# A change to a kernel

A Trainium2 kernel in raw Bass. Each change is traced through the code before it is run; then its result is given, and at the end why.

## The inputs

From the reference program:

~~~python
kernel_name = 'mk_recurrent_d1_jaxref_r4_5720d6'
~~~

The reference program's inputs, by name, type and shape:

~~~text
L0_attn_x: float32 [2, 2048, 256]
L0_attn_Ws: float32 [16, 256]
L0_attn_bs: float32 [16]
L0_attn_Wi: float32 [16, 256]
L0_attn_bi: float32 [16]
L0_attn_Wo: float32 [256, 16]
L0_attn_bo: float32 [256]
L0_attn_Wg: float32 [256, 256]
L0_attn_bg: float32 [256]
L0_attn_ln_w: float32 [256]
L0_attn_ln_b: float32 [256]
L0_attn_A: float32 [16, 16]
L0_ffn_input_ids: int32 [2, 128]
L0_ffn_gate_w: float32 [16, 256]
L0_ffn_gate_b: float32 [16]
L0_ffn_w13: float32 [16, 256, 256]
L0_ffn_w2: float32 [16, 256, 128]
L0_ffn_w13_s: float32 [256, 256]
L0_ffn_w2_s: float32 [256, 128]
~~~

## The kernel

This version passes the check below. Parts that the changes do not touch are left out, as marked.

~~~python
import concourse.bass as bass
from concourse import mybir
from contextlib import ExitStack
import numpy as np
class Counter:
    def __init__(self, handle, unit=1):
        self.handle, self.unit, self.value = handle, unit, 0
    def give(self):
        self.value += self.unit
        return self, self.value
class Queue:
    def __init__(self, counter):
        self.steps, self.counter = [], counter
    def do(self, make, *marks, counter=None, quiet=False):
        mark = None if quiet else (counter or self.counter).give()
        self.steps.append((make, marks, mark))
        return mark
    def emit(self, engine):
        reached = {}
        for make, marks, mark in self.steps:
# ... lines 21 to 25 left out
            if mark is not None:
                instruction.then_inc(mark[0].handle, mark[0].unit)
def recurrent_gated_moe(nc: bass.Bass, x, w13t, w2t, router_wt, router_b, gate_wt, gate_b_row, state_wt, input_wt,
                        state_b, input_b, rec_at, out_wt, out_b_row, ln_w, ln_b, out, x_parts_dram, y_dram, ys_dram):
    f32, f16, bf16, i32, u32 = (mybir.dt.float32, mybir.dt.float16, mybir.dt.bfloat16, mybir.dt.int32,
                                mybir.dt.uint32)
    ALU, ACT, AX = mybir.AluOpType, mybir.ActivationFunctionType, mybir.AxisListType
    P = 128
    T, D = x.shape
    KD = D // P
    NT = T // P
    E = router_wt.shape[2]
    N = rec_at.shape[0]
    F = w2t.shape[0]
    TOPK = 4
    ROUTE_SCALE = 2.5
    EPS = 1e-5
    BT = 4
    NB = NT // BT
    BW = BT * P
    G = P // N
# ... lines 47 to 49 left out
    XS, WS = 16.0, 64.0
    DESCALE = 1.0 / (XS * WS)
    NBLK = T * TOPK // P + E
# ... lines 53 to 58 stand in the diff
        def sb(name, shape, dt=f32):
            return ctx.enter_context(nc.sbuf_tensor(name, shape, dt))
        def sem(name, unit=1):
            return Counter(ctx.enter_context(nc.semaphore(name)), unit)
        x_sb = sb("x_sb", [P, NT, D])
# ... lines 64 to 77 stand in the diff
        newton = sb("newton", [P, 2, NT])
        rstd2 = sb("rstd2", [P, 2, NT])
# ... lines 80 to 82 left out
        before_h = sb("before_h", [P, P], f16)
        ones_h = sb("ones_h", [P, P], f16)
# ... lines 85 to 88 left out
        lnb_sb = sb("lnb_sb", [P, KD])
        router_f = sb("router_f", [P, KD, E])
        router_p = sb("router_p", [P, 2, KD, E], f16)
        router_bias = sb("router_bias", [P, E])
# ... lines 93 to 95 left out
        state_bias = sb("state_bias", [P, 1])
        rec_bd = sb("rec_bd", [P, P])
        bias_rows = sb("bias_rows", [3, 2, D], bf16)
# ... lines 99 to 106 left out
        token_of = sb("token_of", [P, NBLK], u32)
        row_of = sb("row_of", [P, NBLK], u32)
# ... lines 109 to 117 stand in the diff
            at[0] += width
# ... lines 119 to 147 stand in the diff
        nblk_f = scratch_of(1)
# ... lines 149 to 163 stand in the diff
        sh_y = xn_f[:, :, :].rearrange("p (s b) d -> p s b d", s=2)
        PW = 2 * 2 * D
# ... lines 166 to 170 left out
        XG_RING, YS_RING = 6, 4
# ... lines 172 to 178 left out
        FIN_RING = 8
        fin_ring = w_all[:, :, :].rearrange("p e w -> p (e w)")[:, 0:FIN_RING * 2 * (TOPK + 1) * D].bitcast(f32)\
            .rearrange("p (r k d) -> p r k d", r=FIN_RING, k=TOPK + 1)
        bank = [ctx.enter_context(nc.psum_tensor(f"bank{i}", [P, 512], f32)) for i in range(8)]
        s_pe, s_act, s_dve, s_pool = sem("pe_done"), sem("act_done"), sem("dve_done"), sem("pool_done")
        pe, act, dve, pool, sync = Queue(s_pe), Queue(s_act), Queue(s_dve), Queue(s_pool), Queue(None)
        def load(dst, src, name, *marks, queue=None):
            return (queue or sync).do(lambda e: e.dma_start(dst, src), *marks, counter=sem(name, 16))
        XL = 4
        x_view = x.rearrange("(n p) d -> p n d", p=P)
        x_in = [load(x_sb[:, n:n + XL, :], x_view[:, n:n + XL, :], f"x_in{n}") for n in range(0, NT, XL)]
        router_in = load(router_f[:, :, :], router_wt, "router_in", queue=act)
# ... lines 191 to 203 stand in the diff
        z = [pool.do(lambda e, t=t: e.memset(t, 0.0)) for t in
             (ident_h[:, :], ident_f[:, :], shift_f[:, :], rec_bd[:, :], state_pad[:, :, :, :])]
# ... lines 206 to 209 left out
        ones_ready = [pool.do(lambda e, t=t: e.memset(t, 1.0)) for t in
                      (ones_col[:, :], ones_row3[:, :], ones_h[:, :], before_h[:, :], tri_h[:, :, :])]
        before_ready = pool.do(lambda e: e.affine_select(out=before_h[:, :], in_=before_h[:, :], compare_op=ALU.is_gt,
                                                         fill=0.0, base=0, pattern=[[1, P]], channel_multiplier=-1),
                               ones_ready[3])
        for j, cmp in enumerate((ALU.is_ge, ALU.is_gt)):
            tri_ready = pool.do(lambda e, j=j, cmp=cmp: e.affine_select(
# ... lines 217 to 228 stand in the diff
                             counter=s_bd)
# ... lines 230 to 265 stand in the diff
            rstd_ready.append(dve.do(lambda e: e.tensor_tensor(rstd2[:, :, r], rstd2[:, :, r], newton[:, :, r], ALU.mult), y))
        TP = [bank[0], bank[1]]
        tp = {"n": 0, "free": [(), ()]}
        def transposed(src_of, dst, ready, engine, *extra):
# ... lines 270 to 274 left out
            view = tb.rearrange("p (k t) -> p k t", k=KD) if len(dst.shape) == 3 else tb
            copy = (lambda e: e.activation(dst, view, ACT.Copy)) if engine is act else (lambda e: e.tensor_copy(dst, view))
            ev = engine.do(copy, t, *extra)
# ... lines 278 to 308 stand in the diff
                    rt = pe.do(lambda e, n=n, j=j, pa=pa, pw=pw, k=k:
# ... lines 310 to 326 stand in the diff
        ysh_view = ys_dram.rearrange("(n p) d -> p n d", p=P)
        def shared_up(b):
            for half, bk in ((0, SG), (1, SU)):
                steps = [(k, px, pw) for k in range(KD) for px, pw in SPLIT3]
                for j, (k, px, pw) in enumerate(steps):
                    m = pe.do(lambda e, half=half, bk=bk, j=j, k=k, px=px, pw=pw:
                              e.matmul(bk[:, :], w_shared[:, pw * WG + (2 * k + half) * F:pw * WG + (2 * k + half + 1) * F],
# ... lines 334 to 340 stand in the diff
            shared["h"] = (hh, pool.do(lambda e: e.tensor_tensor(sh_parts[:, 1, :], sh_h, sh_parts[:, 0, :], ALU.subtract),
                                       hh))
        def shared_down(b):
            frees = []
            for half, bk in ((0, SG), (1, SU)):
                for i2 in range(2):
                    i = half * 2 + i2
                    for j, (ph, pw) in enumerate(SPLIT3):
                        m = pe.do(lambda e, i=i, i2=i2, j=j, ph=ph, pw=pw, bk=bk:
                                  e.matmul(bk[:, i2 * D:(i2 + 1) * D], sh_parts[:, ph, i * P:(i + 1) * P],
                                           w_shared[:, 2 * WG + pw * W2:2 * WG + (pw + 1) * W2], start=j == 0,
                                           stop=j == 2), *shared["h"], quiet=not (i2 == 1 and j == 2))
# ... lines 353 to 398 stand in the diff
            m = dve.do(lambda e: e.tensor_copy(nblk_f[0:E, :], count_i[0:E, 1:2]), m)
            nb = dve.do(lambda e: e.tensor_copy(nblk_h[0:E, :], nblk_f[0:E, 0:1].to_broadcast([E, P])), m)
            pe.do(lambda e: e.matmul(SMALL[:, 32:32 + E], nblk_h[0:E, :], tri_h[:, 1, :], start=True, stop=True), nb,
                  tri_ready, quiet=True)
# ... lines 403 to 422 stand in the diff
            a = dve.do(lambda e: e.tensor_scalar(part_i[:, 0, :], slot_i, P - 1, None, ALU.bitwise_and), m)
# ... lines 424 to 450 stand in the diff
                                                            None, ALU.min), R["eb"])
        def route_weights():
# ... lines 453 to 455 left out
            m = dve.do(lambda e: e.tensor_tensor(topk_w[:, :, :], topk_w[:, :, :],
                                                 norm[:, :, None].to_broadcast([P, NT, TOPK]), ALU.mult), m)
            R["weights"] = dve.do(lambda e: e.tensor_scalar(topk_w[:, :, :], topk_w[:, :, :], ROUTE_SCALE / WS, None,
# ... lines 459 to 464 stand in the diff
                                                  state_sum[:, :, None, :].to_broadcast([P, KD, G, N])), ssum)
            for k in range(KD):
                sw = dve.do(lambda e, k=k: e.tensor_scalar(state_w[:, k, :], state_sum[:, k, :], lnw_sb[:, k:k + 1], WS,
                                                           ALU.mult, ALU.mult), ssum, lnw_in)
            hi = dve.do(lambda e: e.tensor_copy(state_pad[:, 0, :, MID:P], state_w[:, :, :]), sw, z[4])
            R["state_w"] = dve.do(lambda e: e.tensor_tensor(state_pad[:, 1, :, MID:P], state_w[:, :, :],
# ... lines 471 to 485 stand in the diff
            s_br = sem("bias_rows_in", 16)
            for j in range(3):
                part = dve.do(lambda e, j=j: e.tensor_copy(bias_part[:, j, :, :], bias_f[:, :, :]), b1, last)
                if j < 2:
                    last = dve.do(lambda e, j=j: e.tensor_tensor(bias_f[:, :, :], bias_f[:, :, :], bias_part[:, j, :, :],
                                                                 ALU.subtract), part)
                R["bias_rows"] = sync.do(lambda e, j=j: e.dma_start(bias_rows[j:j + 1, :, :], bias_part[:, j, :, :]), part,
                                         counter=s_br)
            for k in range(KD):
                gw = dve.do(lambda e, k=k: e.tensor_scalar(gate_f[:, k, :], gate_f[:, k, :], lnw_sb[:, k:k + 1], WS,
                                                           ALU.mult, ALU.mult), mm, lnw_in)
            hi = dve.do(lambda e: e.tensor_copy(gate_p[:, 0, :, :], gate_f[:, :, :]), gw)
# ... lines 498 to 504 stand in the diff
            for i in range(BT):
                Z["zn"] = dve.do(lambda e, n=b * BT + i, i=i: e.tensor_scalar(
# ... lines 507 to 519 left out
        def z_input(b):
            ready, Z["ev"] = tuple(Z["ev"][-2:]), []
            Z["ready"] = ready
            steps = [(k, pz, pw) for k in range(KD) for pz, pw in SPLIT3]
            for j, (k, pz, pw) in enumerate(steps):
# ... lines 525 to 531 stand in the diff
                steps = [(k, pz, pw) for k in range(KD) for pz, pw in SPLIT3]
# ... lines 533 to 540 stand in the diff
            gs = act.do(lambda e: e.activation(mix_sb[:, n:n + 2, :].rearrange("p n d -> p (n d)"), GATE[:, :],
                                               ACT.Tanh, scale=0.5 * DESCALE), gm, R["weights"])
# ... lines 543 to 547 left out
        SP = [bank[6], bank[7]]
# ... lines 549 to 579 left out
        s_xg = [sem(f"x_gathered{i}", 16) for i in range(XG_RING)]
        s_ys = [sem(f"y_scattered{i}", 16) for i in range(YS_RING)]
        M = {"gathered": {}, "xg_read": {}, "xT": {}, "gu": {}, "gu_free": {}, "h": {}, "ht_free": (), "yp_free": (),
# ... lines 583 to 707 left out
        def out_weights():
            outw_in = sync.do(lambda e: e.dma_start(zn_f[:, 1, :], out_wt), *Z["f"], counter=sem("outw_in", 16))
# ... lines 710 to 713 left out
            s_ow = sem("outw_placed", 16)
# ... lines 715 to 721 left out
        def out_mix(n):
# ... lines 723 to 736 left out
            O["free"][n % 2] = (a,)
            O["mix", n] = dve.do(lambda e, n=n: e.scalar_tensor_tensor(
# ... lines 739 to 763 stand in the diff
        for b in range(NB):
            side += [(z_norm, b), (z_hi, b), (z_lo, b), (z_transpose, b, 0), (z_transpose, b, 1), (z_input, b),
# ... lines 766 to 795 left out
        s_yin = [sem(f"y_in{i}", 16) for i in range(FIN_RING)]
        y_view = y_dram[0:T * TOPK, :].rearrange("(n p k) d -> p n k d", p=P, k=TOPK)
        s_out = [sem(f"out_stored{i}", 16) for i in range(FIN_RING)]
# ... lines 799 to 844 left out
def kernel(**inputs):
# ... lines 846 to 848 left out
    P = 128
    B, S, D = a["L0_attn_x"].shape
# ... lines 851 to 878 left out
    tokens, topk = B * S, 4
# ... lines 880 to 885 left out
~~~

## The check

Each version is built for the chip and then run in the instruction-level simulator with its race detector on. The run must end, and the outputs must be finite and agree with the reference within bounds. A version can fail by a data race, a semaphore race, a deadlock, NaN or inf, wrong values, a read of memory that it has not written, or a refusal by the build. The simulator fills memory that was never written with NaN and refuses most reads of bytes that still belong to an earlier tile.

## Change 1, to the kernel above

~~~diff
--- before.py
+++ after.py
@@ -53,6 +53,7 @@
     NPAIR = NBLK // 2
     WG, W2 = KD * 2 * F, D
     WE = 2 * WG + 2 * W2
+    STAGES = 4
     SPLIT3 = ((0, 0), (0, 1), (1, 0))
     ctx = ExitStack()
     with ctx:
@@ -64,14 +65,13 @@
         mix_sb = sb("mix_sb", [P, NT, D])
         w_all = sb("w_all", [P, E, WE], f16)
         w_shared = sb("w_shared", [P, WE], f16)
-        w_stage = sb("w_stage", [P, 2, WG + W2])
+        w_stage = sb("w_stage", [P, STAGES, WG + W2])
         xT = sb("xT", [P, 2, KD, T], f16)
         xn_f = sb("xn_f", [P, BT, D])
         xn_parts = sb("xn_parts", [P, 2, BT, 2, D], f16)
         zn_f = sb("zn_f", [P, BT, D])
         zn_parts = sb("zn_parts", [P, BT, 2, D], f16)
         zT = sb("zT", [P, 2, KD, BW], f16)
-        stats = sb("stats", [P, 6])
         mean_var = sb("mean_var", [P, NT, 2])
         var2 = sb("var2", [P, 2, NT])
         root2 = sb("root2", [P, 2, NT])
@@ -109,9 +109,8 @@
         expert_of = sb("expert_of", [1, NBLK], i32)
         hT_sb = sb("hT_sb", [P, 2, 2, 2, P], f16)
         h_parts = sb("h_parts", [P, 2, 2, 2, F], f16)
-        iota_lo = sb("iota_lo", [P, P])
-        iota_blk = sb("iota_blk", [P, NBLK])
-        pad_row = sb("pad_row", [P, NBLK])
+        iota_lo = sb("iota_lo", [P, P], f16)
+        iota_blk = sb("iota_blk", [P, NBLK], f16)
         scratch, at = mix_sb[:, :, :].rearrange("p n d -> p (n d)"), [0]
         def scratch_of(width, pattern=None, dt=f32, rows=P, **dims):
             v = scratch[0:rows, at[0]:at[0] + width]
@@ -119,29 +118,25 @@
             assert at[0] <= NT * D
             v = v if dt is f32 else v.bitcast(dt)
             return v.rearrange(pattern, **dims) if pattern else v
-        bias_in = scratch_of(2 * D, "p (b d) -> p b d", rows=1, b=2)
-        bias_f = scratch_of(2 * D, "p (b d) -> p b d", rows=1, b=2)
-        bias_part = scratch_of(3 * D, "p (j b d) -> p j b d", dt=bf16, rows=1, j=3, b=2)
-        gate_f = scratch_of(KD * D, "p (k d) -> p k d", k=KD)
-        state_f = scratch_of(2 * KD * N, "p (i k n) -> p i k n", i=2, k=KD)
-        state_sum = scratch_of(KD * N, "p (k n) -> p k n", k=KD)
-        state_rep = scratch_of(KD * G * N, "p (k g n) -> p k g n", k=KD, g=G)
-        state_w = scratch_of(KD * N, "p (k n) -> p k n", k=KD)
-        set_up_size = at[0]
         scores = scratch_of(NT * E, "p (n e) -> p n e", e=E)
+        idx_h = scratch_of(NT * TOPK // 2, "p (n k) -> p n k", dt=f16, k=TOPK)
+        chosen = scratch_of(TOPK * NT * E // 2, "p (n k e) -> p n k e", dt=f16, k=TOPK, e=E)
+        chosen_any = scratch_of(NT * E // 2, "p (n e) -> p n e", dt=f16, e=E)
+        chosen_2 = scratch_of(BT * E, "p (n k e) -> p n k e", dt=f16, n=BT, k=2)
+        chosen_batch = scratch_of(E // 2, dt=f16)
+        chosen_before = scratch_of((NB + 1) * E // 2, "p (b e) -> p b e", dt=f16, e=E)
+        slot_e = scratch_of(NT * E, "p (n e) -> p n e", e=E)
+        picked_at = at[0]
         biased = scratch_of(NT * E, "p (n e) -> p n e", e=E)
         top8 = scratch_of(NT * 8, "p (n e) -> p n e", e=8)
         idx8 = scratch_of(NT * 8, "p (n e) -> p n e", dt=u32, e=8)
-        idx_f = scratch_of(NT * TOPK, "p (n k) -> p n k", k=TOPK)
-        chosen = scratch_of(TOPK * NT * E // 2, "p (k n e) -> p k n e", dt=f16, k=TOPK, e=E)
-        chosen_any = scratch_of(NT * E // 2, "p (n e) -> p n e", dt=f16, e=E)
-        slot_e = scratch_of(NT * E, "p (n e) -> p n e", e=E)
-        picked = scratch_of(NT * E, "p (n e) -> p n e", e=E)
+        at[0] = picked_at
+        picked = scratch_of(NT * TOPK * E, "p (n k e) -> p n k e", k=TOPK, e=E)
         slot_f = scratch_of(NT * TOPK, "p (n k) -> p n k", k=TOPK)
         slot_i = scratch_of(NT * TOPK, dt=i32)
         part_i = scratch_of(2 * NT * TOPK, "p (i n) -> p i n", dt=i32, i=2)
         slot_lo = scratch_of(NT * TOPK, "p (n k) -> p n k", k=TOPK)
-        slot_hi = scratch_of(NT * TOPK, "p (n k) -> p n k", k=TOPK)
+        slot_hi = scratch_of(NT * TOPK // 2, "p (n k) -> p n k", dt=f16, k=TOPK)
         entry = scratch_of(NT * TOPK, "p (n k) -> p n k", k=TOPK)
         norm = scratch_of(NT)
         count_i = scratch_of(2, dt=i32)
@@ -149,15 +144,30 @@
         nblk_h = scratch_of(P // 2, dt=f16)
         blk_end = scratch_of(1)
         blk_start = scratch_of(E)
-        at[0] = 0
         ended = scratch_of(NBLK)
+        pad_row = scratch_of(NBLK)
+        stats = scratch_of(NT * 6, "p (n i) -> p n i", i=6)
         empty = scratch_of(NBLK)
         rows_f = scratch_of(NBLK)
         rows_i = scratch_of(NBLK, dt=i32)
-        LO_RING = 4
-        lo_hot = scratch_of(LO_RING * P, "p (r s) -> p r s", r=LO_RING)
-        hi_hot = scratch_of(LO_RING * NBLK, "p (r s) -> p r s", r=LO_RING)
-        assert at[0] <= set_up_size
+        HOT_RING = 2
+        lo_hot = scratch_of(HOT_RING * TOPK * P // 2, "p (r k s) -> p r k s", dt=f16, r=HOT_RING, k=TOPK)
+        hi_hot = scratch_of(HOT_RING * TOPK * NBLK // 2, "p (r k s) -> p r k s", dt=f16, r=HOT_RING, k=TOPK)
+        stage = [w_stage[:, i, :] for i in range(STAGES)]
+        stages, used = w_stage[:, :, :].rearrange("p s w -> p (s w)"), [0]
+        def stage_of(width, pattern=None, **dims):
+            v = stages[:, used[0]:used[0] + width]
+            used[0] += width
+            assert used[0] <= STAGES * (WG + W2)
+            return v.rearrange(pattern, **dims) if pattern else v
+        gate_f = stage_of(KD * D, "p (k d) -> p k d", k=KD)
+        state_f = stage_of(2 * KD * N, "p (i k n) -> p i k n", i=2, k=KD)
+        state_rep = stage_of(KD * G * N, "p (k g n) -> p k g n", k=KD, g=G)
+        state_sum = stage_of(KD * N, "p (k n) -> p k n", k=KD)
+        state_w = stage_of(KD * N, "p (k n) -> p k n", k=KD)
+        bias_in = stage_of(2 * D, "p (b d) -> p b d", b=2)[0:1]
+        bias_f = stage_of(2 * D, "p (b d) -> p b d", b=2)[0:1]
+        bias_part = stage_of(3 * D)[0:1].bitcast(bf16).rearrange("p (j b d) -> p j b d", j=3, b=2)
         sh_silu = xn_parts[:, 0, 0:2, :, :].rearrange("p b i d -> p (b i d)").bitcast(f32)
         sh_h = xn_parts[:, 0, 2:4, :, :].rearrange("p b i d -> p (b i d)").bitcast(f32)
         sh_parts = xn_parts[:, 1, 0:2, :, :].rearrange("p b i d -> p b (i d)")
@@ -191,13 +201,8 @@
         rb_in = load(router_bias[:, :], router_b.broadcast_to([P, E]), "rb_in", queue=act)
         lnw_in = load(lnw_sb[:, :], ln_w, "lnw_in", queue=act)
         lnb_in = load(lnb_sb[:, :], ln_b, "lnb_in", queue=act)
-        gate_in = load(gate_f[:, :, :], gate_wt, "gate_in", queue=act)
-        state_in = load(state_f[:, 0, :, :], state_wt, "state_in", queue=act)
-        input_in = load(state_f[:, 1, :, :], input_wt, "input_in", queue=act)
         sb_in = load(sbias[:, 0:1], state_b, "sb_in", queue=act)
         ib_in = load(sbias[:, 1:2], input_b, "ib_in", queue=act)
-        gb_in = load(bias_in[:, 0, :], gate_b_row, "gb_in", queue=act)
-        ob_in = load(bias_in[:, 1, :], out_b_row, "ob_in", queue=act)
         def diagonal(t, fill_base, zeroed, width=P):
             return pool.do(lambda e: e.affine_select(out=t, in_=t, compare_op=ALU.not_equal, fill=1.0, base=fill_base,
                                                      pattern=[[-1, width]], channel_multiplier=1), zeroed)
@@ -217,12 +222,15 @@
                 out=tri_h[:, j, :], in_=tri_h[:, j, :], compare_op=cmp, fill=0.0, base=0, pattern=[[1, E]],
                 channel_multiplier=-1), ones_ready[4])
         iota_e = iota_blk[:, 0:E]
+        ROW_SHIFT, ROW_BASE = 13, 127 << 10
         def iota(t, pattern, base, step):
             return pool.do(lambda e: e.iota(t, pattern=pattern, base=base, channel_multiplier=step,
                                             allow_small_or_imprecise_dtypes=True))
         iotas = [iota(iota_lo[:, :], [[1, P]], 0, 0), iota(iota_blk[:, :], [[1, NBLK]], 0, 0),
-                 iota(entry[:, :, :], [[P * TOPK, NT], [1, TOPK]], 1, TOPK),
-                 iota(pad_row[:, :], [[P, NBLK]], T * TOPK + 1, 1)]
+                 iota(entry[:, :, :].bitcast(i32), [[P * TOPK, NT], [1, TOPK]], ROW_BASE, TOPK),
+                 iota(pad_row[:, :], [[P, NBLK]], T * TOPK + ROW_BASE, 1)]
+        entry_ready = dve.do(lambda e: e.tensor_scalar(entry[:, :, :].bitcast(i32), entry[:, :, :].bitcast(i32), ROW_SHIFT,
+                                                       None, ALU.logical_shift_left), iotas[2])
         s_bd = sem("rec_in", 16)
         for g in range(G):
             rec_in = sync.do(lambda e, g=g: e.dma_start(rec_bd[g * N:(g + 1) * N, g * N:(g + 1) * N], rec_at), z[3],
@@ -230,36 +238,44 @@
         r_hi = dve.do(lambda e: e.tensor_scalar(router_p[:, 0, :, :], router_f[:, :, :], WS, None, ALU.mult), router_in)
         r_lo = dve.do(lambda e: e.scalar_tensor_tensor(out=router_p[:, 1, :, :], in0=router_f[:, :, :], scalar=WS,
                                                        in1=router_p[:, 0, :, :], op0=ALU.mult, op1=ALU.subtract), r_hi)
-        stage_free, w_ready = [(), ()], {}
-        def prepare_weights(n, e_idx):
+        stage_free, w_ready, staged = [()] * STAGES, {}, {}
+        s_w13 = [sem(f"w13_in{i}", 16) for i in range(STAGES)]
+        s_w2 = [sem(f"w2_in{i}", 16) for i in range(STAGES)]
+        ORDER_E = (E, *range(E))
+        def load_weights(n):
+            e_idx, i = ORDER_E[n], n % STAGES
+            staged[n] = (
+                sync.do(lambda q: q.dma_start(stage[i][:, 0:WG], w13t[:, e_idx, :]), *stage_free[i], counter=s_w13[i]),
+                sync.do(lambda q: q.dma_start(stage[i][:, WG:WG + W2], w2t[:, e_idx, :]), *stage_free[i], counter=s_w2[i]))
+        def split_weights(n):
+            e_idx, st = ORDER_E[n], stage[n % STAGES]
             dst = w_shared[:, :] if e_idx == E else w_all[:, e_idx, :]
-            st = w_stage[:, n % 2, :]
-            a = sync.do(lambda q: q.dma_start(st[:, 0:WG], w13t[:, e_idx, :]), *stage_free[n % 2], counter=s_w13[n % 2])
-            b = sync.do(lambda q: q.dma_start(st[:, WG:WG + W2], w2t[:, e_idx, :]), *stage_free[n % 2], counter=s_w2[n % 2])
-            cols = [(dst[:, 0:WG], dst[:, WG:2 * WG], st[:, 0:WG], a),
-                    (dst[:, 2 * WG:2 * WG + W2], dst[:, 2 * WG + W2:WE], st[:, WG:WG + W2], b)]
             marks = []
-            for hi, lo, src, mark in cols:
-                h = act.do(lambda q, hi=hi, src=src: q.activation(hi, src, ACT.Copy, scale=WS), mark)
-                marks.append(dve.do(lambda q, hi=hi, lo=lo, src=src: q.scalar_tensor_tensor(
-                    out=lo, in0=src, scalar=WS, in1=hi, op0=ALU.mult, op1=ALU.subtract), h))
-            stage_free[n % 2] = tuple(marks)
-            w_ready[e_idx] = tuple(marks)
-        s_w13 = [sem(f"w13_in{i}", 16) for i in range(2)]
-        s_w2 = [sem(f"w2_in{i}", 16) for i in range(2)]
-        SB = NT // 4
-        rstd_ready = []
+            for hi, lo, src in ((dst[:, 0:WG], dst[:, WG:2 * WG], st[:, 0:WG]),
+                                (dst[:, 2 * WG:2 * WG + W2], dst[:, 2 * WG + W2:WE], st[:, WG:WG + W2])):
+                w = act.do(lambda q, src=src: q.activation(src, src, ACT.Copy, scale=WS), *staged[n])
+                h = act.do(lambda q, hi=hi, src=src: q.activation(hi, src, ACT.Copy), w)
+                marks.append(pool.do(lambda q, hi=hi, lo=lo, src=src: q.tensor_tensor(lo, src, hi, ALU.subtract), h))
+            stage_free[n % STAGES], w_ready[e_idx] = (marks[1],), (h, marks[1])
+            if n + STAGES <= E:
+                load_weights(n + STAGES)
+        for n in range(STAGES):
+            load_weights(n)
+        SB = NT // 2
+        rstd_ready, stats_of = [], {}
         def norm_stats(q):
             r = slice(q * SB, (q + 1) * SB)
-            mv = None
             for n in range(q * SB, (q + 1) * SB):
-                st = dve.do(lambda e, n=n: e.bn_stats(stats[:, :], x_sb[:, n, :]), x_in[n // XL], *((mv,) if mv else ()))
-                mv = dve.do(lambda e, n=n: e.bn_aggr(mean_var[:, n, :], stats[:, :]), st)
+                st = dve.do(lambda e, n=n: e.bn_stats(stats[:, n, :], x_sb[:, n, :]), x_in[n // XL])
+            for n in range(q * SB, (q + 1) * SB):
+                mv = dve.do(lambda e, n=n: e.bn_aggr(mean_var[:, n, :], stats[:, n, :]), st)
             v = mean_var[:, r, 1]
             a = dve.do(lambda e: e.tensor_scalar(var2[:, 0, r], v, 1.0, EPS, ALU.mult, ALU.add), mv)
             b = dve.do(lambda e: e.tensor_scalar(var2[:, 1, r], v, 1.0 + EPS, EPS * EPS, ALU.mult, ALU.add), mv)
-            s = act.do(lambda e: e.activation(root2[:, :, r], var2[:, :, r], ACT.Sqrt), a, b)
-            y = dve.do(lambda e: e.reciprocal(rstd2[:, :, r], root2[:, :, r]), s)
+            stats_of[q] = act.do(lambda e: e.activation(root2[:, :, r], var2[:, :, r], ACT.Sqrt), a, b)
+        def norm_scale(q):
+            r = slice(q * SB, (q + 1) * SB)
+            y = dve.do(lambda e: e.reciprocal(rstd2[:, :, r], root2[:, :, r]), stats_of[q])
             y = dve.do(lambda e: e.tensor_tensor(newton[:, :, r], rstd2[:, :, r], rstd2[:, :, r], ALU.mult), y)
             y = dve.do(lambda e: e.tensor_tensor(newton[:, :, r], newton[:, :, r], var2[:, :, r], ALU.mult), y)
             y = dve.do(lambda e: e.tensor_scalar(newton[:, :, r], newton[:, :, r], -0.5 * XS, 1.5 * XS, ALU.mult, ALU.add), y)
@@ -278,31 +294,33 @@
             tp["free"][s], tp["n"] = (ev,), tp["n"] + 1
             return t, ev
         ROUTE = bank[2]
-        parts_free, xf_free, xT_ready, xp_out = {0: (), 1: ()}, (), {}, []
+        parts_free, xf_free, xT_ready, xp_out, xn_made = [(), ()], [(), ()], {}, [], {}
         s_xp = [sem(f"x_parts_out{i}", 16) for i in range(2)]
         xp_view = x_parts_dram.rearrange("(n p) (i d) -> p n i d", p=P, i=2)
-        def x_batch(b):
-            nonlocal xf_free
+        def x_norm(b):
             ready, s = rstd_ready[b * BT // SB], b % 2
+            xf = (xn_f, zn_f)[s]
             for i in range(BT):
-                nx = dve.do(lambda e, n=b * BT + i, i=i: e.tensor_scalar(xn_f[:, i, :], x_sb[:, n, :], mean_var[:, n, 0:1],
+                nx = dve.do(lambda e, n=b * BT + i, i=i: e.tensor_scalar(xf[:, i, :], x_sb[:, n, :], mean_var[:, n, 0:1],
                                                                          rstd2[:, 0, n:n + 1], ALU.subtract, ALU.mult),
-                            ready, *xf_free)
-            xh = act.do(lambda e: e.activation(xn_parts[:, s, :, 0, :], xn_f[:, :, :], ACT.Copy), nx, *parts_free[s])
-            xl = dve.do(lambda e: e.tensor_tensor(xn_parts[:, s, :, 1, :], xn_f[:, :, :], xn_parts[:, s, :, 0, :],
-                                                  ALU.subtract), xh, *parts_free[s])
-            xf_free = (xl,)
-            to_dram = sync.do(lambda e: e.dma_start(xp_view[:, b * BT:(b + 1) * BT, :, :], xn_parts[:, s, :, :, :]), xl,
-                              counter=s_xp[s])
-            xp_out.append(to_dram)
-            made = []
+                            ready, *xf_free[s])
+            xh = act.do(lambda e: e.activation(xn_parts[:, s, :, 0, :], xf[:, :, :], ACT.Copy), nx, *parts_free[s])
+            xl = pool.do(lambda e: e.tensor_tensor(xn_parts[:, s, :, 1, :], xf[:, :, :], xn_parts[:, s, :, 0, :],
+                                                   ALU.subtract), xh, *parts_free[s])
+            xf_free[s], xn_made[b] = (xl,), (xh, xl)
+            xp_out.append(sync.do(lambda e: e.dma_start(xp_view[:, b * BT:(b + 1) * BT, :, :], xn_parts[:, s, :, :, :]), xl,
+                                  counter=s_xp[s]))
+        def x_transpose(b):
+            s, made = b % 2, []
             for part in range(2):
                 t, ev = transposed(lambda j, part=part: xn_parts[:, s, j % BT, part, (j // BT) * P:(j // BT + 1) * P],
-                                   xT[:, part, :, b * BW:(b + 1) * BW], (xl if part else xh,), dve if part else act)
+                                   xT[:, part, :, b * BW:(b + 1) * BW], (xn_made[b][part],), dve if part else act)
                 made.append(ev)
-            parts_free[s] = (t, to_dram)
+            parts_free[s] = (t, xp_out[b])
             xT_ready[b] = tuple(made)
+        R, RANK = {"cols": {}}, bank[3]
         def route_batch(b):
+            cols = slice(b * BT * E, (b + 1) * BT * E)
             order = [(pa, pw, k) for k in range(KD) for pa in range(2) for pw in range(2)]
             for n in range(b * BT, (b + 1) * BT):
                 for j, (pa, pw, k) in enumerate(order):
@@ -310,17 +328,60 @@
                                e.matmul(ROUTE[:, n * E:(n + 1) * E], xT[:, pa, k, n * P:(n + 1) * P],
                                         router_p[:, pw, k, :], start=j == 0, stop=j == len(order) - 1),
                                *xT_ready[b], r_lo, quiet=j < len(order) - 1)
-            return rt
-        for q in range(2):
-            norm_stats(q)
-        for b in range(NB):
-            if b in (1, 3):
-                norm_stats(2 + b // 2)
-            x_batch(b)
+            R["sc"] = act.do(lambda e: e.activation(scores[:, :, :].rearrange("p n e -> p (n e)")[:, cols], ROUTE[:, cols],
+                                                    ACT.Sigmoid, scale=DESCALE), rt)
+        def choose_batch(b):
+            r, first = slice(b * BT, (b + 1) * BT), b * BT
+            bi = dve.do(lambda e: e.tensor_tensor(biased[:, r, :], scores[:, r, :],
+                                                  router_bias[:, None, :].to_broadcast([P, BT, E]), ALU.add),
+                        R["sc"], rb_in)
+            for n in range(first, first + BT):
+                mx = dve.do(lambda e, n=n: e.max(top8[:, n, :], biased[:, n, :]), bi)
+            for n in range(first, first + BT):
+                ix = dve.do(lambda e, n=n: e.max_index(idx8[:, n, :], top8[:, n, :], biased[:, n, :]), mx)
+            m = dve.do(lambda e: e.tensor_copy(idx_h[:, r, :], idx8[:, r, 0:TOPK]), ix)
+            m = dve.do(lambda e: e.tensor_tensor(
+                chosen[:, r, :, :].rearrange("p n k e -> p (n k) e"),
+                idx_h[:, r, :].rearrange("p n k -> p (n k)")[:, :, None].to_broadcast([P, BT * TOPK, E]),
+                iota_e[:, None, :].to_broadcast([P, BT * TOPK, E]), ALU.is_equal), m, iotas[1])
+            def add(out_, a, c, *marks):
+                return dve.do(lambda e: e.tensor_tensor(out_, a, c, ALU.add), *marks)
+            m = add(chosen_2[:, :, :, :], chosen[:, r, 0:2, :], chosen[:, r, 2:4, :], m)
+            any_ = add(chosen_any[:, r, :], chosen_2[:, :, 0, :], chosen_2[:, :, 1, :], m)
+            m = add(chosen_2[:, 0:2, 0, :], chosen_any[:, first:first + 2, :], chosen_any[:, first + 2:first + 4, :], any_)
+            m = add(chosen_batch if b else chosen_before[:, 1, :], chosen_2[:, 0, 0, :], chosen_2[:, 1, 0, :], m)
+            before = R.get("before")
             if b:
-                route_batch(b - 1)
-        rt = route_batch(NB - 1)
-        prepare_weights(0, E)
+                m = add(chosen_before[:, b + 1, :], chosen_before[:, b, :], chosen_batch, m)
+            R["before"] = m
+            out_of = RANK[:, first * E:(first + BT) * E]
+            pe.do(lambda e: e.matmul(out_of, before_h[:, :], chosen_any[:, r, :].rearrange("p n e -> p (n e)"), start=True,
+                                     stop=False), any_, before_ready, quiet=True)
+            if b:
+                pe.do(lambda e: e.matmul(out_of.rearrange("p (t e) -> p t e", e=E), ones_h[:, :],
+                                         chosen_before[:, b:b + 1, :].to_broadcast([P, BT, E]), start=False, stop=False),
+                      before, ones_ready[2], quiet=True)
+            for i in range(BT - 1):
+                R["rank"] = pe.do(lambda e, i=i: e.matmul(
+                    RANK[:, (first + i + 1) * E:(first + BT) * E].rearrange("p (t e) -> p t e", e=E), ones_h[:, :],
+                    chosen_any[:, first + i:first + i + 1, :].to_broadcast([P, BT - 1 - i, E]), start=False,
+                    stop=i == BT - 2), ones_ready[2], quiet=i < BT - 2)
+        norm_stats(0)
+        norm_stats(1)
+        norm_scale(0)
+        for b in range(NB + 3):
+            if b < NB:
+                x_norm(b)
+            if b == 0:
+                norm_scale(1)
+            if 0 <= b - 1 < NB:
+                x_transpose(b - 1)
+            if 0 <= b - 2 < NB:
+                route_batch(b - 2)
+            if b < NB:
+                split_weights(b)
+            if 0 <= b - 3 < NB:
+                choose_batch(b - 3)
         SG, SU = bank[4], bank[5]
         shared = {"free": (), "y_free": [(), ()], "out": []}
         s_sy = [sem(f"shared_y_out{i}", 16) for i in range(2)]
@@ -334,7 +395,7 @@
                                        xT[:, px, k, b * BW:(b + 1) * BW], start=j == 0, stop=j == len(steps) - 1),
                               *w_ready[E], *xT_ready[b], *shared["free"], quiet=j < len(steps) - 1)
                 if half == 0:
-                    sg = act.do(lambda e: e.activation(sh_silu, SG[:, :], ACT.Silu, scale=DESCALE), m)
+                    sg = act.do(lambda e: e.activation(sh_silu, SG[:, :], ACT.Silu, scale=DESCALE), m, *xp_out[-2:])
             hf = dve.do(lambda e: e.scalar_tensor_tensor(out=sh_h, in0=SU[:, :], scalar=DESCALE, in1=sh_silu,
                                                          op0=ALU.mult, op1=ALU.mult), m, sg)
             hh = act.do(lambda e: e.activation(sh_parts[:, 0, :], sh_h, ACT.Copy), hf)
@@ -353,46 +414,16 @@
                 ev = act.do(lambda e, half=half, bk=bk: e.activation(sh_y[:, half, :, :],
                                                                      bk[:, :].rearrange("p (b d) -> p b d", b=2),
                                                                      ACT.Copy, scale=1.0 / WS), m,
-                            *shared["y_free"][half], *xf_free)
+                            *shared["y_free"][half], *xf_free[0])
                 o = sync.do(lambda e, half=half: e.dma_start(ysh_view[:, b * BT + half * 2:b * BT + half * 2 + 2, :],
                                                              sh_y[:, half, :, :]), ev, counter=s_sy[half])
                 shared["y_free"][half] = (o,)
                 frees.append(ev)
             shared["free"], shared["last"] = tuple(frees), m
-        RANK, SMALL, TABLE = bank[3], bank[6], bank[7]
-        R = {}
-        def route_scores():
-            R["sc"] = act.do(lambda e: e.activation(scores[:, :, :].rearrange("p n e -> p (n e)"), ROUTE[:, :],
-                                                    ACT.Sigmoid, scale=DESCALE), rt)
-            bi = dve.do(lambda e: e.tensor_tensor(biased[:, :, :], scores[:, :, :],
-                                                  router_bias[:, None, :].to_broadcast([P, NT, E]), ALU.add),
-                        R["sc"], rb_in)
-            for n in range(NT):
-                mx = dve.do(lambda e, n=n: e.max(top8[:, n, :], biased[:, n, :]), bi)
-            for n in range(NT):
-                ix = dve.do(lambda e, n=n: e.max_index(idx8[:, n, :], top8[:, n, :], biased[:, n, :]), mx)
-            R["xf"] = dve.do(lambda e: e.tensor_copy(idx_f[:, :, :], idx8[:, :, 0:TOPK]), ix)
-        def route_masks():
-            for k in range(TOPK):
-                R["oh"] = dve.do(lambda e, k=k: e.tensor_tensor(
-                    chosen[:, k, :, :], idx_f[:, :, k:k + 1].to_broadcast([P, NT, E]),
-                    iota_e[:, None, :].to_broadcast([P, NT, E]), ALU.is_equal), R["xf"], iotas[1])
-            m = dve.do(lambda e: e.tensor_tensor(chosen_any[:, :, :], chosen[:, 0, :, :], chosen[:, 1, :, :], ALU.add),
-                       R["oh"])
-            for k in (2, 3):
-                m = dve.do(lambda e, k=k: e.tensor_tensor(chosen_any[:, :, :], chosen_any[:, :, :], chosen[:, k, :, :],
-                                                          ALU.add), m)
-            pe.do(lambda e: e.matmul(RANK[:, :], before_h[:, :], chosen_any[:, :, :].rearrange("p n e -> p (n e)"),
-                                     start=True, stop=False), m, before_ready, quiet=True)
-            for n in range(NT - 1):
-                R["rank"] = pe.do(lambda e, n=n: e.matmul(
-                    RANK[:, (n + 1) * E:NT * E].rearrange("p (t e) -> p t e", e=E), ones_h[:, :],
-                    chosen_any[:, n:n + 1, :].to_broadcast([P, NT - 1 - n, E]), start=False, stop=n == NT - 2),
-                    ones_ready[2], quiet=n < NT - 2)
-            for n in range(NT):
-                c = pe.do(lambda e, n=n: e.matmul(SMALL[0:E, 0:1], chosen_any[:, n, :], ones_h[:, 0:1], start=n == 0,
-                                                  stop=n == NT - 1), *([R["sb_done"]] if n == 0 else []),
-                          quiet=n < NT - 1)
+        SMALL, TABLE = bank[6], bank[7]
+        def route_blocks():
+            c = pe.do(lambda e: e.matmul(SMALL[0:E, 0:1], chosen_before[:, NB, :], ones_h[:, 0:1], start=True, stop=True),
+                      R["before"])
             m = dve.do(lambda e: e.tensor_scalar(count_i[0:E, 0:1], SMALL[0:E, 0:1], float(P - 1), None, ALU.add), c)
             m = dve.do(lambda e: e.tensor_scalar(count_i[0:E, 1:2], count_i[0:E, 0:1], 7, None,
                                                  ALU.arith_shift_right), m)
@@ -403,20 +434,17 @@
             be = pe.do(lambda e: e.matmul(SMALL[0:E, 64:65], tri_h[:, 0, :], nblk_h[0:E, 0:1], start=True, stop=True))
             bs = dve.do(lambda e: e.tensor_copy(blk_start[:, :], SMALL[:, 32:32 + E]), be)
             be = dve.do(lambda e: e.tensor_copy(blk_end[0:E, :], SMALL[0:E, 64:65]), be)
-            m = dve.do(lambda e: e.scalar_tensor_tensor(
+            R["slot_e"] = dve.do(lambda e: e.scalar_tensor_tensor(
                 out=slot_e[:, :, :], in0=blk_start[:, None, :].to_broadcast([P, NT, E]), scalar=float(P),
                 in1=RANK[:, :].rearrange("p (n e) -> p n e", e=E), op0=ALU.mult, op1=ALU.add), bs, R["rank"])
-            d = dve.do(lambda e: e.tensor_scalar(ended[0:E, :], iota_blk[0:E, :], blk_end[0:E, 0:1], None, ALU.is_ge), be,
-                       R["bias_rows"])
+            d = dve.do(lambda e: e.tensor_scalar(ended[0:E, :], iota_blk[0:E, :], blk_end[0:E, 0:1], None, ALU.is_ge), be)
             R["eb"] = pe.do(lambda e: e.matmul(SMALL[0:1, 128:128 + NBLK], ones_col[0:E, :], ended[0:E, :], start=True,
                                                stop=True), d, ones_ready[0])
-            R["slot_e"] = m
         def pick(dst, src, ready):
-            m = ready
-            for k in range(TOPK):
-                m = dve.do(lambda e, k=k: e.tensor_tensor(picked[:, :, :], chosen[:, k, :, :], src, ALU.mult), m)
-                m = dve.do(lambda e, k=k: e.tensor_reduce(dst[:, :, k], picked[:, :, :], AX.X, ALU.add), m)
-            return m
+            m = dve.do(lambda e: e.tensor_tensor(picked[:, :, :, :], chosen[:, :, :, :],
+                                                 src[:, :, None, :].to_broadcast([P, NT, TOPK, E]), ALU.mult), ready)
+            return dve.do(lambda e: e.tensor_reduce(dst[:, :, :].rearrange("p n k -> p (n k)"),
+                                                    picked[:, :, :, :].rearrange("p n k e -> p (n k) e"), AX.X, ALU.add), m)
         def route_slots():
             m = pick(slot_f, slot_e[:, :, :], R["slot_e"])
             m = dve.do(lambda e: e.tensor_copy(slot_i, slot_f[:, :, :].rearrange("p n k -> p (n k)")), m)
@@ -424,27 +452,34 @@
             b = dve.do(lambda e: e.tensor_scalar(part_i[:, 1, :], slot_i, 7, None, ALU.arith_shift_right), m)
             dve.do(lambda e: e.tensor_copy(slot_lo[:, :, :].rearrange("p n k -> p (n k)"), part_i[:, 0, :]), a)
             R["slots"] = dve.do(lambda e: e.tensor_copy(slot_hi[:, :, :].rearrange("p n k -> p (n k)"), part_i[:, 1, :]), b)
-        hot_free = [()] * LO_RING
+        hot_free = [()] * HOT_RING
+        POOL_HOTS = (1, 2)
         def table_tile(n):
+            r, marks = n % HOT_RING, []
             for k in range(TOPK):
-                r = (n * TOPK + k) % LO_RING
-                lo = dve.do(lambda e, k=k, r=r: e.tensor_scalar(lo_hot[:, r, :], iota_lo[:, :], slot_lo[:, n, k:k + 1],
-                                                                entry[:, n, k:k + 1], ALU.is_equal, ALU.mult),
-                            R["slots"], iotas[2], *hot_free[r])
-                hi = (pool if k % 4 == 3 else dve).do(
-                    lambda e, k=k, r=r: e.tensor_scalar(hi_hot[:, r, :], iota_blk[:, :], slot_hi[:, n, k:k + 1], None,
-                                                        ALU.is_equal), R["slots"], R["bias_rows"], *hot_free[r])
-                m = pe.do(lambda e, k=k, r=r: e.matmul(TABLE[:, 0:NBLK], lo_hot[:, r, :], hi_hot[:, r, :],
-                                                       start=n == 0 and k == 0, stop=n == NT - 1 and k == TOPK - 1),
-                          lo, hi)
-                hot_free[r] = (m,)
+                marks.append((pool if k >= TOPK - POOL_HOTS[n % 2] else dve).do(
+                    lambda e, k=k: e.tensor_scalar(lo_hot[:, r, k, :], iota_lo[:, :], slot_lo[:, n, k:k + 1],
+                                                   entry[:, n, k:k + 1], ALU.is_equal, ALU.mult),
+                    R["slots"], iotas[0], entry_ready, *hot_free[r]))
+            marks.append(dve.do(lambda e: e.tensor_tensor(
+                hi_hot[:, r, :, :], iota_blk[:, None, :].to_broadcast([P, TOPK, NBLK]),
+                slot_hi[:, n, :, None].to_broadcast([P, TOPK, NBLK]), ALU.is_equal), R["slots"], *hot_free[r]))
+            for k in range(TOPK):
+                m = pe.do(lambda e, k=k: e.matmul(TABLE[:, 0:NBLK], lo_hot[:, r, k, :], hi_hot[:, r, k, :],
+                                                  start=n == 0 and k == 0, stop=n == NT - 1 and k == TOPK - 1),
+                          *marks, quiet=k < TOPK - 1)
+            hot_free[r] = (m,)
             R["table"] = m
         def finish_table():
-            a = dve.do(lambda e: e.tensor_scalar(empty[:, :], TABLE[:, 0:NBLK], 0.0, None, ALU.is_equal), R["table"])
-            m = dve.do(lambda e: e.tensor_tensor(empty[:, :], empty[:, :], pad_row[:, :], ALU.mult), a, iotas[3])
-            m = dve.do(lambda e: e.tensor_tensor(rows_f[:, :], empty[:, :], TABLE[:, 0:NBLK], ALU.add), m)
-            R["rows"] = dve.do(lambda e: e.tensor_scalar(row_of[:, :], rows_f[:, :], -1.0, None, ALU.add), m)
-            m = dve.do(lambda e: e.tensor_scalar(rows_i[:, :], rows_f[:, :], -1.0, float(T * TOPK - 1), ALU.add, ALU.min), m)
+            m = dve.do(lambda e: e.tensor_copy(rows_f[:, :], TABLE[:, 0:NBLK]), R["table"])
+            a = dve.do(lambda e: e.scalar_tensor_tensor(out=empty[:, :], in0=rows_f[:, :], scalar=0.0, in1=pad_row[:, :],
+                                                        op0=ALU.is_equal, op1=ALU.mult), m, iotas[3])
+            m = dve.do(lambda e: e.tensor_scalar(rows_i[:, :], rows_f[:, :].bitcast(i32), ROW_SHIFT, None,
+                                                 ALU.logical_shift_right), m)
+            m = dve.do(lambda e: e.tensor_tensor(rows_f[:, :], empty[:, :], rows_i[:, :], ALU.add), m, a)
+            R["rows"] = dve.do(lambda e: e.tensor_scalar(row_of[:, :], rows_f[:, :], -float(ROW_BASE), None, ALU.add), m)
+            m = dve.do(lambda e: e.tensor_scalar(rows_i[:, :], rows_f[:, :], -float(ROW_BASE), float(T * TOPK - 1), ALU.add,
+                                                 ALU.min), m)
             R["tokens"] = dve.do(lambda e: e.tensor_scalar(token_of[:, :].bitcast(i32), rows_i[:, :], 2, None,
                                                            ALU.arith_shift_right), m)
             R["experts"] = dve.do(lambda e: e.tensor_scalar(expert_of[:, :], SMALL[0:1, 128:128 + NBLK], float(E - 1),
@@ -459,6 +494,12 @@
                                                             ALU.mult), m)
         MID = P - N
         def small_weights():
+            free = tuple(m for marks in stage_free for m in marks)
+            gate_in = load(gate_f, gate_wt, "gate_in", *free)
+            state_in = load(state_f[:, 0, :, :], state_wt, "state_in", *free)
+            input_in = load(state_f[:, 1, :, :], input_wt, "input_in", *free)
+            gb_in = load(bias_in[:, 0, :], gate_b_row, "gb_in", *free)
+            ob_in = load(bias_in[:, 1, :], out_b_row, "ob_in", *free)
             ssum = dve.do(lambda e: e.tensor_tensor(state_sum[:, :, :], state_f[:, 0, :, :], state_f[:, 1, :, :], ALU.add),
                           state_in, input_in)
             srep = dve.do(lambda e: e.tensor_copy(state_rep[:, :, :, :],
@@ -471,15 +512,15 @@
                                                             state_pad[:, 0, :, MID:P], ALU.subtract), hi)
             for k in range(KD):
                 mm = pe.do(lambda e, k=k: e.matmul(SMALL[:, 0:1], state_rep[:, k, :, :].rearrange("p g n -> p (g n)"),
-                                                   lnb_sb[:, k:k + 1], start=k == 0, stop=k == KD - 1), srep, lnb_in)
+                                                   lnb_sb[:, k:k + 1], start=k == 0, stop=k == KD - 1), srep, lnb_in, R["experts"])
             b = dve.do(lambda e: e.tensor_tensor(state_bias[:, :], sbias[:, 0:1], sbias[:, 1:2], ALU.add), sb_in, ib_in)
             R["state_bias"] = dve.do(lambda e: e.tensor_tensor(state_bias[:, :], state_bias[:, :], SMALL[:, 0:1], ALU.add),
                                      b, mm)
-            R["sb_done"] = R["state_bias"]
             for k in range(KD):
                 mm = pe.do(lambda e, k=k: e.matmul(TABLE[0:1, 0:D], lnb_sb[:, k:k + 1], gate_f[:, k, :], start=k == 0,
-                                                   stop=k == KD - 1), gate_in, lnb_in)
+                                                   stop=k == KD - 1), gate_in, lnb_in, R["tokens"], R["rows"])
             b0 = dve.do(lambda e: e.tensor_tensor(bias_f[:, 0, :], bias_in[:, 0, :], TABLE[0:1, 0:D], ALU.add), gb_in, mm)
+            R["bias_0"] = b0
             b1 = dve.do(lambda e: e.tensor_scalar(bias_f[:, 0, :], bias_f[:, 0, :], 1.0 / DESCALE, None, ALU.mult), b0)
             last = dve.do(lambda e: e.tensor_scalar(bias_f[:, 1, :], bias_in[:, 1, :], 1.0 / DESCALE, None, ALU.mult),
                           ob_in)
@@ -498,7 +539,7 @@
             R["gate_w"] = dve.do(lambda e: e.tensor_tensor(gate_p[:, 1, :, :], gate_f[:, :, :], gate_p[:, 0, :, :],
                                                            ALU.subtract), hi)
         U, GATE = bank[6], bank[7]
-        Z = {"f": (), "parts": (), "T": (), "gate": ()}
+        Z = {"f": xf_free[1], "parts": (), "T": (), "gate": ()}
         gate_ready = {}
         def z_norm(b):
             ready = rstd_ready[b * BT // SB]
@@ -525,7 +566,7 @@
                 R["u"] = pe.do(lambda e, j=j, k=k, pz=pz, pw=pw:
                                e.matmul(U[:, :], state_pad[:, pw, k, MID - b * N:MID - b * N + P], zT[:, pz, k, :],
                                         start=b == 0 and j == 0, stop=b == NB - 1 and j == len(steps) - 1),
-                               *ready, R["state_w"], R["experts"], quiet=j < len(steps) - 1)
+                               *ready, R["state_w"], R["state_bias"], quiet=j < len(steps) - 1)
         def z_gate(b, half):
             for i2 in range(2):
                 i = half * 2 + i2
@@ -533,8 +574,8 @@
                 for j, (k, pz, pw) in enumerate(steps):
                     pe.do(lambda e, i=i, i2=i2, j=j, k=k, pz=pz, pw=pw:
                           e.matmul(GATE[:, i2 * D:(i2 + 1) * D], zT[:, pz, k, i * P:(i + 1) * P], gate_p[:, pw, k, :],
-                                   start=j == 0, stop=False), R["gate_w"], *Z["ready"], *Z["gate"], R["tokens"],
-                          R["rows"], quiet=True)
+                                   start=j == 0, stop=False), R["gate_w"], R["bias_0"], *Z["ready"], *Z["gate"],
+                          quiet=True)
                 gm = pe.do(lambda e, i2=i2: e.matmul(GATE[:, i2 * D:(i2 + 1) * D], ones_row3[:, :], bias_rows[:, 0, :],
                                                      start=False, stop=True), R["bias_rows"], ones_ready[1])
             n = b * BT + half * 2
@@ -739,25 +780,22 @@
                 out=mix_sb[:, n, :], in0=xn_f[:, n % BT, :], scalar=1.0 / XS, in1=mix_sb[:, n, :], op0=ALU.mult,
                 op1=ALU.add), a, q)
             O["q", n] = (O["mix", n],)
-        small_weights()
-        route_scores()
+        route_blocks()
         shared_up(0)
-        route_masks()
+        route_slots()
         shared_down(0)
-        shared_up(1)
-        route_slots()
-        shared_down(1)
         for n in range(NT):
             table_tile(n)
-            if n % 4 == 1 and 2 + n // 4 < NB:
-                shared_up(2 + n // 4)
-            if n % 4 == 3 and 2 + n // 4 < NB:
-                shared_down(2 + n // 4)
-            if n % 2 == 0:
-                prepare_weights(1 + n // 2, n // 2)
+            if n % 4 == 1 and 1 + n // 4 < NB:
+                shared_up(1 + n // 4)
+            if n % 4 == 3 and 1 + n // 4 < NB:
+                shared_down(1 + n // 4)
+            if n % 3 == 0 and NB + n // 3 <= E:
+                split_weights(NB + n // 3)
         finish_table()
         route_weights()
-        all_w = tuple(m for e_idx in range(E) for m in w_ready[e_idx])[-2:]
+        small_weights()
+        all_w = w_ready[E - 1]
         gu_first = (R["sc"], R["slot_e"])
         M["yp_free"], M["ht_free"] = shared["free"], shared["free"]
         side = []
~~~

### Trace

1. Hunks, in order.
- `STAGES = 4`; `w_stage` doubles; `stats` and `pad_row` move into `scratch`; the iotas become f16.
- `scratch` is laid out anew, `picked` over `biased/top8/idx8`; set-up tiles move into `w_stage`.
- Five small loads move into `small_weights`; `entry` becomes shifted bits (`entry_ready`).
- `load_weights`/`split_weights` form a 4-slot ring (`s_w13`, `s_w2`); `SB = NT // 2`; `norm_scale` is split off.
- `x_norm`/`x_transpose` alternate `xn_f`/`zn_f`; `xl` moves to Pool.
- The Sigmoid on `ROUTE` (bank 2) runs per batch; `choose_batch` writes `RANK` (bank 3); a new pipelined loop drives these.
- `sg` waits on `xp_out[-2:]`; `route_blocks`, `pick`, `table_tile` and `finish_table` are rewritten.
- New waits on banks 6 and 7; new main order.

2. Sizes. The old `RANK[:, :]` view gives NT·E = 512, and the old `prepare_weights` loop gives E = NT/2. So NT = 32, E = 16, NB = 8, T = 4096, NBLK = 144. The transposed view of KD·512 f16 values in one bank and the two D-wide halves of `SG` fit D = 256, KD = 2. F = 128, WG + W2 = 768, and the `MID - b * N` window fits N = 16.

3. Space. `scratch` in words: 2512 up to `picked_at`, 4560 after `picked` (2048), 5392 after `entry`, 5508 after `blk_start`, 6420 after `rows_i`, 7508 after both hot rings (512 + 576). That is under 8192. `stage_of`: 512 + 64 + 256 + 32 + 32 + 512 + 512 + 768 = 2688 ≤ 3072. SBUF grows by 6144 − 1144 = 5000 bytes per partition; the total cannot be formed, as allocations are left out.

4. Weight ring. Are all 17 sets loaded and split? Loads 0–3 come first, then `n + STAGES <= E` gives 4–16. Splits: b = 0–7, then `NB + n // 3` for n = 0, 3, …, 24 gives 8–16. Load 4 waits on `marks[1]` of split 0. That Pool op waits on the second `h`, which ACT runs after its other three ops, and it follows `marks[0]` in the Pool queue on the same partitions. Each slot's semaphore has one DMA in flight, at 16, 32, …. The ring closes.

5. x pipeline. `x_norm(b)` waits on `parts_free[s]`, set by `x_transpose(b - 2)` one trip earlier as `(t, xp_out[b-2])`. This also keeps `s_xp[s]` to one DMA in flight. `xf_free[s]` holds `xl`, which waits on `xh`. `Z["f"] = xf_free[1]` is read after the loop, so it is `xl` of batch 7. `rstd_ready[b * 4 // 16]` needs index 1 from b = 4, and `norm_scale(1)` is called at b = 0. No gap here.

6. Bank 2. Writer: `e.matmul(ROUTE[:, n * E:(n + 1) * E], ...)`, with waits `*xT_ready[b], r_lo`. Reader: `activation(scores..., ROUTE[:, cols], ACT.Sigmoid)`, with wait `rt`. The removed `route_scores` read the bank once, after the last matmul. Does the PE write of batch j+1 wait for the Sigmoid of batch j?
- Trip 2: `x_norm(2)`, `x_transpose(1)`, `route_batch(0)` (Sigmoid 0 on columns 0:64), `split_weights(2)`. There is no `choose_batch`, since b − 3 = −1.
- Trip 3: `x_norm(3)`, `x_transpose(2)`, `route_batch(1)` (PE writes columns 64:128), `split_weights(3)`, `choose_batch(0)`.

7. Every PE wait between `route_batch(0)` and `route_batch(1)`:
- `x_transpose(2)` waits on `xn_made[2]`. `xh(2)` was queued on ACT in trip 2 ahead of Sigmoid 0. `xl(2)` on Pool waits on `xh(2)` and `parts_free[0]` of batch 0, and sits behind split 1 only.
- `tp["free"]` holds the evacuations of `x_transpose(1)`, which are queued ahead of Sigmoid 0. The wait lines inside `transposed` (270–274) are left out, but these are the only marks it holds.
- `route_batch(1)` waits on `xT_ready[1]`, the same evacuations, and on `r_lo`.
No mark in this list follows Sigmoid 0. The ACT read of bank 2 and the PE writes of batch 1 into bank 2 are unordered, on all 128 partitions.

8. Do disjoint columns save it? The Trainium skill, "PSUM — Partial Sum Buffer", states that two engines on one bank and quadrant collide even at disjoint columns, and that guards go by bank and quadrant, not by address. ACT also carries the weight splits and `xh`, so Sigmoid 0 may start late. This is a bank conflict.

9. Later trips. In trip 3, `choose_batch(0)` waits on `R["sc"]`, which by then is Sigmoid 1. Its `RANK` matmul waits on `any_`, so PE reaches `route_batch(2)` only after Sigmoid 1. The same holds through trip 9: `choose_batch(5)` in trip 8 waits on Sigmoid 6 before `route_batch(7)`. Only the pair Sigmoid 0 / batch 1 is open.

10. Bank 3. Batch b opens with `start=True` on columns 64b:64b+64 and closes before batch b+1 starts. The clear touches bits, not data, so earlier ranks stay. The only reader, `slot_e`, waits on the last `R["rank"]`. `chosen_before[:, 1]` is written at b = 0 and first read at b = 1; index 0 is never read. Counts per partition are at most 32, exact in f16.

11. Row encoding. Rows 0–16383 plus 130048, shifted by 13, give fp32 exponents 127–142 with 10 mantissa bits. The largest value is 2^15·(2 − 2^−10) = 65504, exact in f16. Each table cell gets one nonzero product, so the right shift restores the integer; empty cells shift to 0 and take `pad_row`, which is below 2^24. The two pointer scalars `slot_lo` and `entry` are both f32. No Pool op names PSUM.

12. `picked` overwrites `biased`, `top8` and `idx8`. It waits on `R["slot_e"]`, a DVE mark later than the last `max_index` and the `idx_h` copy. `hot_free[r]` is the fourth matmul of the tile; the Trainium skill, "TensorE: Matmul & The Clock Gate", gives matmuls completion in program order, which covers the three quiet ones.

13. Banks 6 and 7. The `eb` matmul waits on `d`, after both copies out of `SMALL`. `small_weights` waits on `R["experts"]` for `SMALL` and on `R["tokens"]` for `TABLE`. `U` waits on `R["state_bias"]` and `GATE` on `R["bias_0"]`, the last readers. The moved loads wait on all four `stage_free` marks before reusing `w_stage`. `sg` waits for the last two DMAs out of `xn_parts`. These all hold.

14. Forecast. One fault stands: Sigmoid 0 reading bank 2 against the matmuls of `route_batch(1)`, with no ordering path on any schedule, met early in trip 3. The SBUF total stays open, but its growth is small. The version should fail as a PSUM bank conflict; it would pass only if disjoint columns of one bank are not counted as a conflict.

Verdict before the run: it fails with a data race (chance of passing: 27 in 100).

### Result

The version failed with a data race.

~~~text
PsumBankConflict: PSUM bank conflict (core 0): PE WRITE(bank2) and the earlier Activation READ(bank2) both use PSUM bank 2, partitions 0-31, and nothing orders them: the earlier instruction is Activation instruction #22 and engine PE is only synchronized with Activation instructions through #21.
Prior Instruction I-9739 : ACT Activation wait:S[pe_done]>=8 out=[dt.float32@mix_sb_set:[[8192, 128], [1, 64]]] in=[dt.float32@bank2_set:[[512, 128], [1, 64]], 0, 0.0009765625, 0] func=ActivationFunctionType.Sigmoid  update:S[act_done]++1
Current Instruction I-143 :  PE Matmult out=[dt.float32@bank2_set+64:[[512, 128], [1, 16]]] in=[dt.float16@router_p_set:[[64, 128], [1, 16]], dt.float16@xT_set+512:[[16384, 128], [1, 128]]] start_tensor_calc=True stop_tensor_calc=False tile_size=(128, 128) tile_position=(0, 0) 
~~~

## Trying a fix

Steps 6 to 8 found this fault: Activation #22, the Sigmoid over bank 2 columns 0:64, against the PE matmul at `bank2_set+64`, with PE synchronized only through #21. The repair tried here makes each batch's `ROUTE` matmuls wait for the preceding batch's `R["sc"]`.

~~~diff
--- before.py
+++ after.py
@@ -328,5 +328,5 @@
                                e.matmul(ROUTE[:, n * E:(n + 1) * E], xT[:, pa, k, n * P:(n + 1) * P],
                                         router_p[:, pw, k, :], start=j == 0, stop=j == len(order) - 1),
-                               *xT_ready[b], r_lo, quiet=j < len(order) - 1)
+                               *xT_ready[b], r_lo, *((R["sc"],) if b else ()), quiet=j < len(order) - 1)
             R["sc"] = act.do(lambda e: e.activation(scores[:, :, :].rearrange("p n e -> p (n e)")[:, cols], ROUTE[:, cols],
                                                     ACT.Sigmoid, scale=DESCALE), rt)
~~~

When `route_batch(b)` is written, `R["sc"]` is still the Sigmoid of batch b − 1, so the wait covers every earlier read of bank 2. That Sigmoid needs only the preceding batch's `rt`, already ahead in the PE queue, and older ACT work, so no cycle forms. No space or semaphore is added. Banks 3, 6 and 7 look guarded; the remaining risk is a second fault in rewritten or left-out code that this one hid. Chance of passing: 84 in 100.

The patched version passed the check.

The run confirms that the wait on the previous `R["sc"]` closes the bank 2 conflict and that the check finds no second fault; the patched version was not run on a chip. The patch cures the fault. By step 9 only the wait at b = 1 adds order, so that wait alone would do. It gives up the overlap of Sigmoid 0 with the matmuls of batch 1. No hunk is proven alone.

## Why change 1 failed

The rule is in the Trainium skill, "PSUM — Partial Sum Buffer": two engines on one bank and quadrant collide even at disjoint columns. In the passing kernel `route_scores` read the bank once, waiting on `rt` of the last batch, so no write followed that read within routing.

A chip would be harmed whenever the two overlap in time: that page gives `PSUM_COLLISION`, status 1004, and mostly wrong data for the colliding reader, here the routing scores.

The trace in hindsight. Steps 6 to 8 decided it.

Step 7 is false in "sits behind split 1 only": on Pool, `xl(2)` also follows the set-up ops, `xl(0)`, split 0 and `xl(1)`. All of these are independent of Sigmoid 0, which is queued on ACT after every ACT op that they wait for, so the finding holds.

Step 7 rested on the left-out waits in `transposed`; "only synchronized with Activation instructions through #21" confirms that none of them follows Sigmoid 0. Step 2 inferred the shapes; the message confirms KD·E = 32, KD·T = 8192 and NT·D = 8192, not N or F.

The result settles both doubts of step 14: the build fitted in SBUF, and disjoint columns count. Step 9, that later pairs are ordered, follows from the code; the patched version waits at every batch after the first, so its pass does not test that step.

To carry over. When a single read of a PSUM bank is split into per-batch reads inside a pipelined loop, check that the next batch's matmuls into that bank are ordered after the previous read, by a wait of their own or by an earlier one, or use another bank or other quadrants of it, since disjoint columns do not separate engines. Check the first trips by hand, where a later stage that orders the steady state has not started yet.
